# A change to a kernel

A Trainium2 kernel in raw Bass. Each change is traced through the code before it is run; then its result is given, and at the end why.

## The inputs

From the reference program:

~~~python
kernel_name = 'mk_lm_tower_d1_tok_ids1024_r4_bc5884'
~~~

The reference program's inputs, by name, type and shape:

~~~text
x: int32 [128, 128]
L0_tok_weights: float32 [1026, 256]
L0_attn_in_proj_weight: float32 [768, 256]
L0_attn_in_proj_bias: float32 [768]
L0_attn_out_proj_weight: float32 [256, 256]
L0_attn_out_proj_bias: float32 [256]
L0_ffn_router_w: float32 [256, 8]
L0_ffn_w_gate: float32 [8, 256, 128]
L0_ffn_w_up: float32 [8, 256, 128]
L0_ffn_w_down: float32 [8, 128, 256]
L0_ffn_ws_gate: float32 [256, 256]
L0_ffn_ws_up: float32 [256, 256]
L0_ffn_ws_down: float32 [256, 256]
~~~

## The kernel

This version passes the check below. Parts that the changes do not touch are left out, as marked.

~~~python
from contextlib import ExitStack
import concourse.bass as bass
from concourse import mybir
import numpy as np
ALU = mybir.AluOpType
ACT = mybir.ActivationFunctionType
AX = mybir.AxisListType
F32 = mybir.dt.float32
F32R = mybir.dt.float32r
BF16 = mybir.dt.bfloat16
I32 = mybir.dt.int32
U32 = mybir.dt.uint32
P = 128
NB = 128
D = 256
K = D // P
H = 16
HD = D // H
SLOT = 32
QUADS = H // 4
E = 8
# ... lines 22 to 26 left out
NPOS = NB + 1
def even(n):
    return n + n % 2
OFFSET = [sum(even(i + 2) for i in range(b)) for b in range(NB + 1)]
ROWS = OFFSET[NB]
CT = 3
C = CT * P
NC = ROWS // C
assert NC * C == ROWS and NC % 2 == 0
GB = 8
NG = NB // GB
# ... lines 38 to 41 left out
C_ID, C_TRI, C_DIAG, C_IOTA, C_COL, C_OFF, C_HEAD = 0, 128, 192, 448, 576, 704, 832
C_KEEP, C_ALL = 448, 896
W_GU, W_DN, W_O, W_R, W_ALL = 0, 5120, 7680, 8192, 8208
# ... lines 45 to 71 left out
BATCHES = batches()
HOT = 96
EARLY = 9
READY = sum(OFFSET[b0] < C for _, b0, _ in BATCHES)
assert all(g < EARLY for g, b0, _ in BATCHES if OFFSET[b0] < C)
def tower(nc, x, table, consts, rows_of, w_qk, w_v, b_qk, b_v, b_o, w_ffn, out):
    ctx = ExitStack()
    with ctx:
        def sb(name, shape, dt=F32):
            return ctx.enter_context(nc.sbuf_tensor(name, shape, dt))
        def sem(name):
            return ctx.enter_context(nc.semaphore(name))
        biased_dram = nc.dram_tensor("biased_rows", (NPOS, D), F32, kind="Internal").ap()
        rows_dram = nc.dram_tensor("compact_rows", (ROWS, D), F32, kind="Internal").ap()
        psum = ctx.enter_context(nc.psum_tensor("psum", [P, 8, 512], F32))
        bank = [psum[:, i, :] for i in range(8)]
        den = psum[:, 0:4, :].rearrange("p q (h b) -> p (q h) b", b=NB)
# ... lines 89 to 95 left out
        ctxT = sb("ctxT", [P, K, ROWS])
        keep = sb("keep", [P, C_KEEP])
        pos_row = sb("pos_row", [P, NB], U32)
        rows_sb = sb("rows_sb", [P, CT * (NC + 1)], I32)
        table_idx = sb("table_idx", [P, 2, CT], U32)
        out_idx = sb("out_idx", [P, 2, WB], U32)
        vals = sb("vals", [P, NB + D])
        small = sb("small", [P, 192])
# ... lines 104 to 107 left out
        ctx_hi = sb("ctx_hi", [P, K, C], F32R)
        ctx_lo = sb("ctx_lo", [P, K, C], F32R)
        region = sb("region", [P, 10496])
        def part(base, at, *dims):
            n = int(np.prod(dims))
            v = base[:, at:at + n]
            if len(dims) == 1:
                return v
            names = "abcd"[:len(dims)]
            return v.rearrange(f"p ({' '.join(names)}) -> p {' '.join(names)}",
                               **{m: d for m, d in zip(names, dims)})
        ident = keep[:, C_ID:C_ID + P]
        tri = part(keep, C_TRI, E, E)
        diag = keep[0:H, C_DIAG:C_DIAG + D]
        count = vals[:, 0:NB]
        v = vals[:, NB:NB + D]
        ET = part(region, 0, H, P)
        rden = part(region, 2048, 2, H * GB)
        cv = part(region, 2304, 2, GB, D)
        ctxn = part(region, 6400, 2, GB, D)
# ... lines 128 to 131 left out
        xnT = part(region, 3840, K, NPOS + 1)
        qT = part(region, 4100, QUADS, NPOS + 1)
        kT = part(region, 4620, QUADS, NPOS + 1)
        cst = part(region, 5140, C_ALL - C_KEEP)
        b_v_sb = part(region, 5588, D)
        b_o_sb = part(region, 5844, D)
        b_qk_sb = part(region, 6100, 2 * QUADS)
        Es = part(region, 6400, H, NPOS)
        w_v_sb = part(region, 8464, K, D)
        scan = part(region, 8976, 2, 2, NB // 2 + NB)
        x_sb = region[:, 9744:9744 + NB].bitcast(I32)
        pos = part(region, 9872, NB)
        valid = part(region, 10000, NB)
        Qd = part(region, 10128, QUADS, H)
        iota = cst[:, C_IOTA - C_KEEP:C_IOTA - C_KEEP + P]
        col = cst[:, C_COL - C_KEEP:C_COL - C_KEEP + NB]
        off = cst[:, C_OFF - C_KEEP:C_OFF - C_KEEP + NB]
        head_mask = cst[:, C_HEAD - C_KEEP:C_HEAD - C_KEEP + QUADS * H].rearrange("p (g h) -> p g h", g=QUADS)
        flat = ctxT[:, :, :].rearrange("p k r -> p (k r)")
        stage = flat[:, 0:W_ALL]
        onehot = flat[:, W_ALL:W_ALL + P * NB // 2].bitcast(BF16).rearrange("p (b q) -> p b q", b=NB)
# ... lines 153 to 161 stand in the diff
        mv = small[:, 18:24].rearrange("p (t s) -> p t s", s=2)
        rstd = small[:, 24:27]
        veps = small[:, 27:30]
        minus_half = small[:, 30:33]
        smax = small[:, 57:73]
        nmax = small[:, 73:89]
        qmax = small[0:H, 89:90]
# ... lines 169 to 174 stand in the diff
        lmax, lsum, lrec = small[:, 98:101], small[:, 101:104], small[:, 104:107]
        weight = small[:, 107:107 + 2 * CT * E].rearrange("p (b t e) -> p b t e", b=2, t=CT)
        den_more = small[:, 171:187]
        dcount = small[0:H, 155:171]
        Ed = small[0:H, 33:49]
        ones16 = small[0:H, 94:96]
        special = sb("special", [H, D + P + 2])
        Vb = region[0:H, 10192:10192 + D]
        cVb = special[:, 0:D]
        m129 = special[:, 0:D]
        E129 = special[:, D:D + P + 1]
        Vdiag = flat[0:H, W_ALL + P * NB // 2:W_ALL + P * NB // 2 + D]
        ETk = flat[0:H, W_ALL + P * NB // 2 + D:W_ALL + P * NB // 2 + D + P]
        ET129 = sb("ET129", [P, H])
        ld_table, ld_x, ld_const, ld_w, ld_bias, ld_stage, ld_rows = (
            sem(n) for n in ("ld_table", "ld_x", "ld_const", "ld_w", "ld_bias", "ld_stage", "ld_rows"))
        zeroed = sem("zeroed")
        dve_step = sem("dve_step")
        table_var, table_rstd, table_norm, table_biased = (
            sem(n) for n in ("table_var", "table_rstd", "table_norm", "table_biased"))
        biased_stored = sem("biased_stored")
        xnT_ps, xnT_sb, qk_ps, qk_sb, v_ps, v_sb = (
            sem(n) for n in ("xnT_ps", "xnT_sb", "qk_ps", "qk_sb", "v_ps", "v_sb"))
        qd_ready, score_ps, score_max, score_exp = (
            sem(n) for n in ("qd_ready", "score_ps", "score_max", "score_exp"))
        et_ps, et_sb = sem("et_ps"), sem("et_sb")
        pos_ready, hot_dve, hot_pool = sem("pos_ready"), sem("hot_dve"), sem("hot_pool")
        count_ps, count_sb, den_ps = sem("count_ps"), sem("count_sb"), sem("den_ps")
        special_sb = sem("special_sb")
        more_ps, more_sb = sem("more_ps"), sem("more_sb")
        split_act, split_dve, split_pool = sem("split_act"), sem("split_dve"), sem("split_pool")
# ... lines 206 to 212 stand in the diff
        bn_done, veps_done = sem("bn_done"), sem("veps_done")
        xn_done, xT_ps, xhi_done, xlo_done = sem("xn_done"), sem("xT_ps"), sem("xhi_done"), sem("xlo_done")
        router_ps, lmax_done, tanh_done, weight_done = (
            sem("router_ps"), sem("lmax_done"), sem("tanh_done"), sem("weight_done"))
        r_step, r_order = sem("r_step"), sem("r_order")
        gate_done, up_done, silu_done, hid_done = sem("gate_done"), sem("up_done"), sem("silu_done"), sem("hid_done")
        hhi_done, hlo_done, down_done, acc_done, acc_half = (
            sem("hhi_done"), sem("hlo_done"), sem("down_done"), sem("acc_done"), sem("acc_half"))
        passed = sem("passed")
        filled = sem("filled")
        idx_done, gidx_done = sem("idx_done"), sem("gidx_done")
        emb_in, stored_a, stored_b, gathered, gath_free = (
            [sem(f"{n}{i}") for i in range(2)] for n in ("emb_in", "stored_a", "stored_b", "gathered", "gath_free"))
        stored = (stored_a, stored_a, stored_b)
        def after(eng, s, value):
            if not (isinstance(value, int) and value <= 0):
                eng.wait_ge(s, value)
        def after_alone(eng, s, value):
            after(eng, s, value)
# ... lines 232 to 240 stand in the diff
                count[0] += 1
                ins.then_inc(s, 1)
                eng.wait_ge(s, count[0])
            return one
        block = ctx.enter_context(nc.Block())
# ... lines 246 to 253 left out
        def _(sp):
# ... lines 255 to 263 left out
            sp.dma_start(b_v_sb, b_v.to_broadcast([P, D])).then_inc(ld_bias, 16)
            sp.dma_start(b_o_sb, b_o.to_broadcast([P, D])).then_inc(ld_bias, 16)
            sp.dma_start(rows_sb[:, :], rows_of).then_inc(ld_rows, 16)
            sp.dma_start(stage, w_ffn).then_inc(ld_stage, 16)
            sp.wait_ge(ld_const, 32)
            sp.dma_start(rows_dram.rearrange("(p r) d -> p r d", p=P),
                         keep[:, 0:D].unsqueeze(1).to_broadcast([P, ROWS // P, D])).then_inc(filled, 16)
            sp.wait_ge(table_biased, 2)
            sp.dma_start(biased_dram[0:P, :], t2b[:, 0, :]).then_inc(biased_stored, 16)
            sp.dma_start(biased_dram[P:P + 1, :], t2b[0:1, 1, :]).then_inc(biased_stored, 16)
# ... lines 274 to 276 left out
            def store(c, par):
                for t0, t1 in ((0, 2), (2, CT)):
                    after(sp, acc_done, 15 * c + 12 + t1)
                    sp.dma_start(rows_dram[bass.ds(c * C + t0 * P, (t1 - t0) * P), :].rearrange("(t p) d -> p t d", p=P),
                                 acc[:, par, t0:t1]).then_inc(stored[t0][par], 16)
            def write_out(m, par, b0, n):
                after(sp, gathered[par], nth(m, par, 16 * WB) + 16 * n)
                sp.dma_start(out[:, bass.ds(b0, n), :], gath[:, par, 0:n, :]).then_inc(gath_free[par], 16)
# ... lines 285 to 296 left out
            sp.wait_ge(biased_stored, 32)
        @block.tensor
        def _(pe):
            mm = nc.tensor.matmul
# ... lines 301 to 339 left out
            for h in range(H):
                last = nc.tensor.transpose(bank[4 + h // 4][:, (h % 4) * P:(h % 4 + 1) * P], Es[:, h, 0:P], ident)
                if h % 4 == 3:
                    last.then_inc(et_ps, 1)
            nc.tensor.transpose(bank[1][0:H, 0:P], Es[:, :, P], ident).then_inc(et_ps, 1)
            pe.wait_ge(score_exp, 9)
            nc.tensor.transpose(bank[2][:, 0:H], E129[:, 0:P], ident[0:H, 0:H]).then_inc(et_ps, 1)
            pe.wait_ge(pos_ready, 1)
            pe.wait_ge(zeroed, 2)
            for b in range(NB):
                if b % GB == 0:
                    pe.wait_ge(hot_dve if b < HOT else hot_pool, (b % HOT) // GB + 1)
                last = mm(bank[3][:, b:b + 1], onehot[:, b, :], ones_bf, start=True, stop=True)
            last = mm(bank[3][0:H, 256:257], is129.to_broadcast([P, H]), ones_bf, start=True, stop=True)
            last.then_inc(count_ps, 1)
# ... lines 355 to 357 left out
            mm(bank[4][:, 0:H], ETk, dcount, start=True, stop=True).then_inc(more_ps, 1)
            for h in range(H):
                last = mm(den[:, h, :], ET[:, h, :], count, start=True, stop=True)
            last.then_inc(den_ps, 1)
# ... lines 362 to 368 stand in the diff
                    if b1 == NB:
                        pe.wait_ge(last_sb, 1)
                        o = OFFSET[NB] - OFFSET[b0]
                        last = mm(bank[6 + k][:, o - 2:o], m129[:, k * P:(k + 1) * P], ones16, start=True, stop=True)
# ... lines 373 to 402 stand in the diff
            def split3(o, lhs, rhs, start, stop):
                mm(o, lhs[0], rhs[0], start=start, stop=False)
# ... lines 405 to 411 stand in the diff
                elif i == 1:
                    after(pe, r_step, c)
                elif i in (2, 3, 4):
                    after(pe, h2_done, 3 * c + i - 1)
                else:
                    after(pe, xlo_done, 3 * c + i - 4)
            def project(c, par, t):
                after(pe, ctxhi_done, c + 1)
                after(pe, ctxlo_done, c + 1)
                front_free(c, t)
                for k in range(K):
                    lhs = (ctx_hi[:, k, t * P:(t + 1) * P], ctx_lo[:, k, t * P:(t + 1) * P])
                    last = split3(front_bank(c, par, t)[:, 0:D], lhs, (wo_hi[:, k * D:(k + 1) * D], wo_lo[:, k * D:(k + 1) * D]),
                                  k == 0, k == K - 1)
                last.then_inc(proj_done, 1)
            def transpose_x(c, par, t):
                after(pe, xn_done, 3 * c + t + 1)
# ... lines 429 to 435 stand in the diff
                front_free(c, 6)
                o = front_bank(c, par, 6)
                for t in range(CT):
                    cols = slice(t * P, (t + 1) * P)
                    for k in range(K):
                        mm(o[:, t * 16:t * 16 + 16], xT_hi[:, par, k, cols], wr[:, k, :, :].rearrange("p a e -> p (a e)"),
                           start=(k == 0), stop=False)
                    for k in range(K):
                        last = mm(o[:, t * 16:t * 16 + E], xT_lo[:, par, k, cols], wr[:, k, 0, :], start=False, stop=(k == K - 1))
                last.then_inc(router_ps, 1)
            def block_in(c, par, j, which, done, free):
                after(pe, free, 10 * c + j - 1)
                o = bank[2 * (j % 2) + which][:, 0:C]
                for k in range(K):
                    at = ((2 * j + which) * K + k) * P
                    last = split3(o, (wgu_hi[:, at:at + P], wgu_lo[:, at:at + P]), (xT_hi[:, par, k, :], xT_lo[:, par, k, :]),
                                  k == 0, k == K - 1)
# ... lines 453 to 457 left out
            def down(c, par, p, t):
# ... lines 459 to 462 left out
                for e in range(2):
                    j = 2 * p + e
                    slot = (10 * par + j) % 4
                    lhs = (hid_hi[:, slot, t * P:(t + 1) * P], hid_lo[:, slot, t * P:(t + 1) * P])
                    rhs = (wdn_hi[:, j * D:(j + 1) * D], wdn_lo[:, j * D:(j + 1) * D])
                    if p < 4:
                        last = split3(o[:, e * D:(e + 1) * D], lhs, rhs, True, True)
# ... lines 470 to 484 stand in the diff
                for p in range(5):
                    ahead = [[], [lambda: project(nxt, npar, 0), lambda: project(nxt, npar, 1)],
                             [lambda: project(nxt, npar, 2)],
                             [lambda: transpose_x(nxt, npar, 0), lambda: transpose_x(nxt, npar, 1)],
# ... lines 489 to 506 left out
            for t in range(CT):
                down(NC - 1, 1, 4, t)
        @block.scalar
        def _(act):
            A = nc.scalar.activation
            act.wait_ge(xnT_ps, 1)
            A(xnT, bank[0][:, 0:K * (NPOS + 1)].rearrange("p (k n) -> p k n", k=K), ACT.Copy).then_inc(xnT_sb, 1)
            act.wait_ge(ld_bias, 48)
            for i in range(2 * QUADS):
                act.wait_ge(qk_ps, i // 2 + 1)
                dst = (qT if i < QUADS else kT)[:, i % QUADS, :]
                N1 = NPOS + 1
                A(dst, bank[1 + i // 2][:, (i % 2) * N1:(i % 2 + 1) * N1], ACT.Identity,
                  bias=b_qk_sb[:, i:i + 1]).then_inc(qk_sb, 1)
            for i in range(8):
                act.wait_ge(score_max, i + 1)
                for j in range(2):
                    h = 4 * (2 * (i // 4) + j) + i % 4
                    last = A(Es[:, h, :], bank[i][:, j * NPOS:(j + 1) * NPOS], ACT.Exp, bias=nmax[:, h:h + 1], scale=SCALE)
# ... lines 526 to 531 stand in the diff
            act.wait_ge(et_ps, 5)
            A(ETk, bank[1][0:H, 0:P], ACT.Copy).then_inc(et_sb, 1)
            act.wait_ge(et_ps, 6)
            A(ET129[:, :], bank[2][:, 0:H], ACT.Copy).then_inc(et_sb, 1)
            act.wait_ge(ld_stage, 16)
            A(wgu_hi[:, :], stage[:, W_GU:W_DN], ACT.Copy).then_inc(split_act, 1)
            A(wdn_hi[:, :], stage[:, W_DN:W_O], ACT.Copy).then_inc(split_act, 1)
            A(wo_hi[:, :], stage[:, W_O:W_R], ACT.Copy).then_inc(split_act, 1)
            A(wr[:, :, 0, :], stage[:, W_R:W_ALL].rearrange("p (k e) -> p k e", k=K), ACT.Copy).then_inc(split_act, 1)
# ... lines 541 to 543 left out
            def cv_part(g):
                after(act, unit_ps, QUADS * (g - 1))
                for i in range(5):
                    last = A(cv[:, g % 2, i, :], v, ACT.Copy, scale=count[:, GB * g + i:GB * g + i + 1])
                last.then_inc(cv_act, 1)
            act.wait_ge(score_ps, 9)
            act.wait_ge(biased_stored, 32)
            act.wait_ge(special_sb, 1)
            cv_part(0)
            cv_part(1)
# ... lines 554 to 577 stand in the diff
                A(xT_hi[:, par, :, t * P:(t + 1) * P], front_bank(c, par, 3 + t)[:, 0:D].rearrange("p (k n) -> p k n", k=K),
                  ACT.Copy).then_inc(xhi_done, 1)
            def tanh_half(c):
                after(act, lmax_done, c + 1)
                A(logit[:, 3, :], logit[:, 2, :], ACT.Tanh, scale=0.5).then_inc(tanh_done, 1)
            def silu(c, j):
                n = 10 * c + j
                after(act, gate_done, n + 1)
                after(act, hid_done, n - 1)
                A(sg[:, j % 2, :], bank[2 * (j % 2)][:, 0:C], ACT.Silu).then_inc(silu_done, 1)
            def hid_high(c, par, j):
                after(act, hid_done, 10 * c + j + 1)
                after(act, down_done, 15 * c + 3 * ((j - 4) // 2 + 1))
# ... lines 591 to 596 stand in the diff
                for p in range(5):
                    silu(c, 2 * p)
                    hid_high(c, par, 2 * p)
                    if p == 0:
                        tanh_half(c)
# ... lines 602 to 611 left out
        def _(dve):
            V = nc.vector
            link = follow(dve, dve_step, [0])
# ... lines 615 to 622 left out
            V.tensor_scalar(veps[:, 0:2], mv[:, 0:2, 1], EPS, None, ALU.add).then_inc(table_var, 1)
            dve.wait_ge(table_rstd, 1)
            for t in range(2):
                V.tensor_scalar(t2n[:, t, :], t2[:, t, :], mv[:, t, 0:1], rstd[:, t:t + 1],
                                ALU.subtract, ALU.mult).then_inc(table_norm, 1)
            dve.wait_ge(ld_bias, 48)
            for t in range(2):
                V.tensor_tensor(t2b[:, t, :], t2[:, t, :], b_o_sb, ALU.add).then_inc(table_biased, 1)
# ... lines 631 to 635 left out
            src, step = 0, 1
            while step < NB:
                link(V.tensor_tensor(scan[:, 1 - src, :, Z:], scan[:, src, :, Z:], scan[:, src, :, Z - step:Z + NB - step], ALU.max))
                src, step = 1 - src, 2 * step
# ... lines 640 to 644 left out
            V.tensor_scalar(is129, pos[:, NB - 1:NB], float(NPOS), None, ALU.is_equal).then_inc(pos_ready, 1)
            def hots(i):
                cols = slice(GB * i, GB * (i + 1))
                V.tensor_tensor(onehot[:, cols, :], iota.unsqueeze(1).to_broadcast([P, GB, P]),
                                pos[:, cols].unsqueeze(2).to_broadcast([P, GB, P]), ALU.is_equal).then_inc(hot_dve, 1)
# ... lines 650 to 652 left out
            V.tensor_tensor(v, bank[5][:, 0:D], b_v_sb, ALU.add).then_inc(v_sb, 1)
            V.tensor_tensor(Vb, bank[5][0:H, D:2 * D], b_v_sb[0:H, :], ALU.add).then_inc(v_sb, 1)
            dve.wait_ge(qk_sb, 8)
            V.tensor_tensor(Qd, head_mask, qT[:, :, P:P + 1].to_broadcast([P, QUADS, H]), ALU.mult).then_inc(qd_ready, 1)
            for i in range(8):
# ... lines 658 to 660 left out
                V.tensor_scalar(nmax[:, h0:h0 + 5:4], smax[:, h0:h0 + 5:4], -SCALE, None, ALU.mult).then_inc(score_max, 1)
            dve.wait_ge(score_ps, 9)
            link(V.tensor_reduce(qmax, bank[0][0:H, 0:NPOS], axis=AX.X, op=ALU.max))
            V.tensor_scalar(qmax, qmax, -SCALE, None, ALU.mult).then_inc(score_max, 1)
            for i in range(2, HOT // GB):
                hots(i)
            dve.wait_ge(count_ps, 1)
            V.tensor_copy(count, bank[3][:, 0:NB]).then_inc(count_sb, 1)
            V.tensor_copy(c129, bank[3][0:H, 256:257]).then_inc(count_sb, 1)
# ... lines 670 to 672 left out
            V.tensor_scalar(dcount, keep[0:H, C_ID:C_ID + H], c129, None, ALU.mult)
            V.tensor_scalar(Ed, keep[0:H, C_ID:C_ID + H], E129[:, P:P + 1], None, ALU.mult)
            link(V.tensor_scalar(cVb, Vb, c129, None, ALU.mult))
            V.tensor_tensor(Vdiag, cVb, diag, ALU.mult).then_inc(special_sb, 1)
            dve.wait_ge(split_act, 4)
            V.tensor_tensor(wdn_lo[:, :], stage[:, W_DN:W_O], wdn_hi[:, :].bitcast(F32), ALU.subtract).then_inc(split_dve, 1)
            V.tensor_tensor(wo_lo[:, :], stage[:, W_O:W_R], wo_hi[:, :].bitcast(F32), ALU.subtract).then_inc(split_dve, 1)
            V.tensor_tensor(wr[:, :, 1, :], stage[:, W_R:W_ALL].rearrange("p (k e) -> p k e", k=K),
                            wr[:, :, 0, :].bitcast(F32), ALU.subtract).then_inc(split_dve, 1)
# ... lines 682 to 726 stand in the diff
                after_alone(dve, stats_done, 3 * (c + 1))
                for t in range(CT):
                    last = V.bn_aggr(mv[:, t, :], stats[:, t, :])
                last.then_inc(bn_done, 1)
                after(dve, bn_done, c + 1)
                V.tensor_scalar(veps, mv[:, :, 1], EPS, None, ALU.add).then_inc(veps_done, 1)
            def normalise(c, par):
# ... lines 734 to 746 stand in the diff
            def softmax_in(c, par):
                after(dve, router_ps, c + 1)
                ps = front_bank(c, par, 6)[:, 0:CT * 16].rearrange("p (t a e) -> p t a e", a=2, e=E)
                V.tensor_copy(L[0], ps[:, :, 1, :]).then_inc(r_order, 1)
                after(dve, r_order, R * c + 1)
                V.tensor_tensor(L[1], ps[:, :, 0, :], L[0], ALU.add).then_inc(r_step, 1)
                after(dve, r_step, c + 1)
                V.tensor_reduce(lmax, L[1], axis=AX.X, op=ALU.max).then_inc(r_order, 1)
                after(dve, r_order, R * c + 2)
                V.tensor_tensor(L[2], L[1], lmax.unsqueeze(2).to_broadcast([P, CT, E]), ALU.subtract).then_inc(lmax_done, 1)
            def softmax_out(c, par):
                mine = L[1].unsqueeze(3).to_broadcast([P, CT, E, E])
                other = L[1].unsqueeze(2).to_broadcast([P, CT, E, E])
                V.tensor_tensor(G[0], other, mine, ALU.is_equal).then_inc(r_order, 1)
                after(dve, r_order, R * c + 3)
                V.tensor_tensor(G[0], G[0], tri.unsqueeze(1).to_broadcast([P, CT, E, E]), ALU.mult)
                V.tensor_tensor(G[1], other, mine, ALU.is_gt).then_inc(r_order, 1)
                after(dve, r_order, R * c + 4)
                V.tensor_tensor(G[0], G[0], G[1], ALU.add).then_inc(r_order, 1)
                after(dve, r_order, R * c + 5)
                V.tensor_reduce(L[4], G[0], axis=AX.X, op=ALU.add).then_inc(r_order, 1)
                after(dve, tanh_done, c + 1)
                V.tensor_scalar(L[5], L[3], -1.0, 1.0, ALU.mult, ALU.add).then_inc(r_order, 1)
                after(dve, r_order, R * c + 7)
                V.reciprocal(L[5], L[5]).then_inc(r_order, 1)
                after(dve, r_order, R * c + 8)
                V.scalar_tensor_tensor(L[3], L[3], 1.0, L[5], ALU.add, ALU.mult).then_inc(r_order, 1)
                after(dve, r_order, R * c + 9)
                V.tensor_reduce(lsum, L[3], axis=AX.X, op=ALU.add).then_inc(r_order, 1)
                after(dve, r_order, R * c + 10)
                V.reciprocal(lrec, lsum)
                V.scalar_tensor_tensor(L[5], L[4], TOP - 0.5, L[3], ALU.is_lt, ALU.mult).then_inc(r_order, 1)
                after(dve, r_order, R * c + 11)
                V.tensor_tensor(weight[:, par], L[5], lrec.unsqueeze(2).to_broadcast([P, CT, E]), ALU.mult).then_inc(weight_done, 1)
            def hidden(c, j):
# ... lines 782 to 786 left out
                V.tensor_tensor(hid[:, j % 2, :], bank[2 * (j % 2) + 1][:, 0:C], sg[:, j % 2, :], ALU.mult).then_inc(hid_done, 1)
            def add_experts(c, par, p, t):
# ... lines 789 to 791 left out
                a = acc[:, par, t, :]
                after(dve, acc_done, 15 * c + U - 2)
                if p < 4:
                    if p == 0:
                        after(dve, weight_done, c + 1)
                    w = weight[:, par, t, :]
                    V.scalar_tensor_tensor(a, b[:, 0:D], w[:, 2 * p:2 * p + 1], a, ALU.mult, ALU.add).then_inc(acc_half, 1)
                    after(dve, acc_half, 12 * c + U + 1)
# ... lines 800 to 813 stand in the diff
                for p in range(5):
                    def back(t):
                        if p > 0:
                            add_experts(c, par, p - 1, t)
# ... lines 818 to 820 left out
                    if p == 1 and not last:
                        residual(nxt, npar, 0)
                    if p == 2 and not last:
                        residual(nxt, npar, 2)
                        variance(nxt)
                    if p == 3 and not last:
                        x_low(nxt, npar, 0)
                    if p == 4 and not last:
                        x_low(nxt, npar, 2)
# ... lines 830 to 841 left out
                    if p == 2 and not last:
                        normalise(nxt, npar)
            all_chunks(dve, chunk)
            for t in range(CT):
                add_experts(NC - 1, 1, 4, t)
        @block.gpsimd
        def _(pool):
            G = nc.gpsimd
            G.memset(t2[:, 1, :], 0.0).then_inc(zeroed, 1)
            G.memset(minus_half, -0.5)
            G.memset(ones2, 1.0)
            G.memset(ones_bf, 1.0)
            G.memset(scan[:, :, :, 0:NB // 2], 0.0).then_inc(zeroed, 1)
            pool.wait_ge(zeroed, 2)
            pool.wait_ge(table_var, 1)
            G.tensor_tensor(rstd[:, 0:2], veps[:, 0:2], minus_half[:, 0:2], ALU.pow).then_inc(table_rstd, 1)
            pool.wait_ge(pos_ready, 1)
            for i in range((NB - HOT) // GB):
                for b in range(HOT + GB * i, HOT + GB * (i + 1)):
                    last = G.tensor_scalar(onehot[:, b, :], iota, pos[:, b:b + 1], None, ALU.is_equal)
# ... lines 862 to 869 stand in the diff
            pool.wait_ge(special_sb, 1)
            for g in range(NG):
                after(pool, unit_ps, QUADS * (g - 1))
# ... lines 873 to 889 stand in the diff
                        after(pool, gath_free[par], nth(m, par, 16) + 16)
                        G.tensor_copy(out_idx[:, par, 0:n], pos_row[:, bass.ds(b0, n)]).then_inc(gidx_done, 1)
                        after_alone(pool, gidx_done, m + 1)
                    G.indirect_dma_start(out=gath[:, par, i, :], out_offset=None, in_=rows_dram[:, :],
                                         in_offset=bass.IndirectOffsetOnAxis(ap=out_idx[:, par, i:i + 1], axis=0)
                                         ).then_inc(gathered[par], 16)
                return step
            def hid_low(c, par, j):
# ... lines 898 to 916 stand in the diff
                result = gather(c - 1, 1 - par, (c - 1) * WB, n)
                for j in range(FB):
                    hid_low(c, par, j)
                    if not last:
                        if j < CT:
                            rows(j)
                        if j == 0:
                            ctx_low(c + 1)
                        if j == 4:
                            inverse_std(c + 1)
# ... lines 927 to 932 left out
            for par in range(2):
                pool.wait_ge(stored_a[par], 16 * (NC // 2))
                pool.wait_ge(stored_b[par], 16 * (NC // 2))
                pool.wait_ge(emb_in[par], 16 * CT * len(range(par, NC + 1, 2)))
# ... lines 937 to 974 left out
~~~

## The check

Each version is built for the chip and then run in the instruction-level simulator with its race detector on. The run must end, and the outputs must be finite and agree with the reference within bounds. A version can fail by a data race, a semaphore race, a deadlock, NaN or inf, wrong values, a read of memory that it has not written, or a refusal by the build. The simulator fills memory that was never written with NaN and refuses most reads of bytes that still belong to an earlier tile. The race detector takes semaphore waits and drains, with what follows from them, as order. Queue order serves between TensorE's matmuls and transposes, except in the row-tile case below; on another engine it does not order a compute instruction's write after an earlier compute instruction's read, whatever the distance. It also counts as data races, when nothing orders them, two engines on one PSUM bank and 32-partition quadrant, reads included; two matmuls from different row tiles of one tiling mode into one bank and quadrant; and two Pool instructions in which different Q7 cores both read or both write the same 16 partitions, the cores being counted from each operand's start partition. A wait on an engine's compute instruction covers its earlier compute instructions. Most reads of SBUF or PSUM bytes last written under another tensor's name are refused, padding included.

## Change 1, to the kernel above

~~~diff
--- before.py
+++ after.py
@@ -153,9 +153,13 @@
         hid = part(region, 0, 2, C)
         sg = part(region, 2 * C, 2, C)
         xn = part(region, 4 * C, CT, D)
-        emb = part(region, 2304, 2, CT, D)
-        acc = part(region, 3840, 2, CT, D)
+        rows_acc = part(region, 2304, 2, 2, CT, D)
+        emb, acc = rows_acc[:, :, 0], rows_acc[:, :, 1]
         gath = part(region, 6400, 2, WB, D)
+        first_at = ROWS - CT * D
+        assert first_at >= OFFSET[GB * (NG - 1)]
+        emb_first = ctxT[:, 0, first_at:].rearrange("p (t d) -> p t d", d=D)
+        xn_first = ctxT[:, 1, first_at:].rearrange("p (t d) -> p t d", d=D)
         logit = part(region, 5376, 6, CT * E)
         cmp = part(region, 5520, 2, CT * E * E)
         stats = small[:, 0:18].rearrange("p (t s) -> p t s", s=6)
@@ -169,6 +173,7 @@
         e129 = small[0:H, 90:91]
         c129 = small[0:H, 91:92]
         rden129 = small[0:H, 92:93]
+        warm = small[:, 93:94]
         ones2 = small[:, 94:96]
         ones_bf = small[:, 96:97].bitcast(BF16)[:, 0:1]
         is129 = small[:, 97:98].bitcast(BF16)[:, 0:1]
@@ -206,7 +211,7 @@
         cv_act, cv_pool = sem("cv_act"), sem("cv_pool")
         unit_ps, unit_norm, rden_ready = sem("unit_ps"), sem("unit_norm"), sem("rden_ready")
         tr_ps = [sem("tr_ps0"), sem("tr_ps1")]
-        tr_act, tr_dve = sem("tr_act"), sem("tr_dve")
+        tr_out = sem("tr_out")
         last_ps, last_sb = sem("last_ps"), sem("last_sb")
         ctxhi_done, ctxlo_done = sem("ctxhi_done"), sem("ctxlo_done")
         proj_done, h2_done, stats_done, rstd_done = sem("proj_done"), sem("h2_done"), sem("stats_done"), sem("rstd_done")
@@ -232,9 +237,11 @@
             eng.sem_inc(passed, 1)
         def nth(c, par, each):
             return (each // 2) * (c - par)
+        def first_chunk(c):
+            return isinstance(c, int) and c == 0
         def front_bank(c, par, i):
-            if isinstance(c, int) and c == 0:
-                return bank[(1, 2, 3, 1, 2, 3, 4)[i]]
+            if first_chunk(c):
+                return bank[(1, 2, 3, 1, 2, 3, 1)[i]]
             return bank[6 + (par + i) % 2]
         def follow(eng, s, count):
             def one(ins):
@@ -362,7 +369,7 @@
             def transposes(g):
                 def step(n, b0, b1, k):
                     pe.wait_ge(unit_norm, QUADS * (g + 1))
-                    after(pe, (tr_act, tr_dve)[k], n)
+                    after(pe, tr_out, K * n + k - 1)
                     for b in range(b0, b1):
                         o = OFFSET[b] - OFFSET[b0]
                         last = nc.tensor.transpose(bank[6 + k][:, o:o + P], ctxn[:, g % 2, b - GB * g, k * P:(k + 1) * P], ident)
@@ -373,30 +380,6 @@
                     last.then_inc(tr_ps[k], 1)
                 return [lambda n=n, b0=b0, b1=b1, k=k: step(n, b0, b1, k)
                         for n, (gg, b0, b1) in enumerate(BATCHES) if gg == g for k in range(K)]
-            pe.wait_ge(more_sb, 1)
-            for g in range(NG):
-                pe.wait_ge(cv_act, g + 1)
-                pe.wait_ge(cv_pool, g + 1)
-                work = transposes(g - 1) if g else []
-                for q in range(QUADS):
-                    u = QUADS * g + q
-                    after(pe, unit_norm, u - 1)
-                    for i in range(4):
-                        h = 4 * q + i
-                        o = bank[4 + u % 2][:, i * P:(i + 1) * P].rearrange("p (b d) -> p b d", b=GB)
-                        whole = g < NG - 1
-                        last = mm(o, ET[:, h, :], cv[:, g % 2, :, h * HD:(h + 1) * HD], start=True, stop=whole)
-                        if not whole:
-                            last = mm(o[:, GB - 1, :], ETk, Vdiag[:, h * HD:(h + 1) * HD], start=False, stop=True)
-                    last.then_inc(unit_ps, 1)
-                    if work:
-                        work.pop(0)()
-                assert not work
-            pe.wait_ge(rden_ready, NG)
-            mm(bank[0][0:H, 0:D], ET129[:, :], cv[:, (NG - 1) % 2, GB - 1, :], start=True, stop=False)
-            mm(bank[0][0:H, 0:D], Ed, cVb, start=False, stop=True)
-            mm(bank[0][0:H, D:D + 1], ET129[:, :], count[:, NB - 1:NB], start=True, stop=False)
-            mm(bank[0][0:H, D:D + 1], Ed, c129, start=False, stop=True).then_inc(last_ps, 1)
             pe.wait_ge(split_act, 4)
             pe.wait_ge(split_dve, 3)
             pe.wait_ge(split_pool, 1)
@@ -405,7 +388,7 @@
                 mm(o, lhs[0], rhs[1], start=False, stop=False)
                 return mm(o, lhs[1], rhs[0], start=False, stop=stop)
             def front_free(c, i):
-                if isinstance(c, int) and c == 0:
+                if first_chunk(c):
                     return
                 if i == 0:
                     after(pe, xlo_done, 3 * c - 1)
@@ -429,7 +412,7 @@
                 front_free(c, 3 + t)
                 o = front_bank(c, par, 3 + t)
                 for k in range(K):
-                    last = nc.tensor.transpose(o[:, k * P:(k + 1) * P], xn[:, t, k * P:(k + 1) * P], ident)
+                    last = nc.tensor.transpose(o[:, k * P:(k + 1) * P], (xn_first if first_chunk(c) else xn)[:, t, k * P:(k + 1) * P], ident)
                 last.then_inc(xT_ps, 1)
             def route(c, par):
                 after(pe, xlo_done, 3 * (c + 1))
@@ -470,15 +453,38 @@
                     else:
                         last = split3(o[:, 0:D], lhs, rhs, e == 0, e == 1)
                 last.then_inc(down_done, 1)
+            pe.wait_ge(more_sb, 1)
+            for g in range(NG):
+                pe.wait_ge(cv_act, g + 1)
+                pe.wait_ge(cv_pool, g + 1)
+                work = transposes(g - 1) if g else []
+                for q in range(QUADS):
+                    u = QUADS * g + q
+                    after(pe, unit_norm, u - 1)
+                    for i in range(4):
+                        h = 4 * q + i
+                        o = bank[4 + u % 2][:, i * P:(i + 1) * P].rearrange("p (b d) -> p b d", b=GB)
+                        whole = g < NG - 1
+                        last = mm(o, ET[:, h, :], cv[:, g % 2, :, h * HD:(h + 1) * HD], start=True, stop=whole)
+                        if not whole:
+                            last = mm(o[:, GB - 1, :], ETk, Vdiag[:, h * HD:(h + 1) * HD], start=False, stop=True)
+                    last.then_inc(unit_ps, 1)
+                    if g == NG - 1 and q < CT:
+                        pe.wait_ge(rden_ready, NG)
+                        project(0, 0, q)
+                    if work:
+                        work.pop(0)()
+                assert not work
+            mm(bank[0][0:H, 0:D], ET129[:, :], cv[:, (NG - 1) % 2, GB - 1, :], start=True, stop=False)
+            mm(bank[0][0:H, 0:D], Ed, cVb, start=False, stop=True)
+            mm(bank[0][0:H, D:D + 1], ET129[:, :], count[:, NB - 1:NB], start=True, stop=False)
+            mm(bank[0][0:H, D:D + 1], Ed, c129, start=False, stop=True).then_inc(last_ps, 1)
             for t in range(CT):
-                project(0, 0, t)
+                transpose_x(0, 0, t)
             for step in transposes(NG - 1):
                 step()
-            for t in range(CT):
-                transpose_x(0, 0, t)
             route(0, 0)
-            pe.wait_ge(tr_act, len(BATCHES))
-            pe.wait_ge(tr_dve, len(BATCHES))
+            pe.wait_ge(tr_out, K * len(BATCHES))
             def chunk(c, par, first=False, last=False):
                 nxt, npar = c + 1, 1 - par
                 after(pe, xlo_done, 3 * (c + 1))
@@ -526,6 +532,7 @@
                 last.then_inc(score_exp, 1)
             act.wait_ge(score_max, 9)
             A(E129, bank[0][0:H, 0:NPOS], ACT.Exp, bias=qmax, scale=SCALE).then_inc(score_exp, 1)
+            A(warm, ident[:, 0:1], ACT.Silu)
             for i in range(4):
                 act.wait_ge(et_ps, i + 1)
                 A(ET[:, 4 * i:4 * i + 4, :].rearrange("p h q -> p (h q)"), bank[4 + i][:, :], ACT.Copy).then_inc(et_sb, 1)
@@ -554,24 +561,24 @@
             def ctx_high(c):
                 after(act, proj_done, 3 * c)
                 A(ctx_hi[:, :, :], ctxT[:, :, bass.ds(c * C, C)], ACT.Copy).then_inc(ctxhi_done, 1)
-            for g in range(NG):
+            def columns_out(g):
+                for n, (gg, b0, b1) in enumerate(BATCHES):
+                    if gg == g:
+                        for k in range(K):
+                            act.wait_ge(tr_ps[k], n + 1)
+                            if n == 0 and k == 0:
+                                act.wait_ge(split_dve, 3)
+                                act.wait_ge(split_pool, 1)
+                                act.wait_ge(split_act, 4)
+                                act.wait_ge(count_ps, 1)
+                            A(ctxT[:, k, OFFSET[b0]:OFFSET[b1]], bank[6 + k][:, 0:OFFSET[b1] - OFFSET[b0]], ACT.Copy).then_inc(tr_out, 1)
+            for g in range(NG - 1):
                 if g + 2 < NG:
                     cv_part(g + 2)
-                for n, (gg, b0, b1) in enumerate(BATCHES):
-                    if gg == g:
-                        act.wait_ge(tr_ps[0], n + 1)
-                        if n == 0:
-                            act.wait_ge(split_dve, 3)
-                            act.wait_ge(split_pool, 1)
-                            act.wait_ge(split_act, 4)
-                            act.wait_ge(count_ps, 1)
-                        A(ctxT[:, 0, OFFSET[b0]:OFFSET[b1]], bank[6][:, 0:OFFSET[b1] - OFFSET[b0]], ACT.Copy).then_inc(tr_act, 1)
+                columns_out(g)
                 if g == EARLY:
-                    act.wait_ge(tr_dve, READY)
-                    act.wait_ge(tr_act, READY)
+                    act.wait_ge(tr_out, K * READY)
                     ctx_high(0)
-            act.wait_ge(tr_act, len(BATCHES))
-            act.wait_ge(tr_dve, len(BATCHES))
             def x_high(c, par, t):
                 after(act, xT_ps, 3 * c + t + 1)
                 after(act, up_done, 10 * (c - 1))
@@ -591,6 +598,8 @@
                 A(hid_hi[:, (10 * par + j) % 4, :], hid[:, j % 2, :], ACT.Copy).then_inc(hhi_done, 1)
             for t in range(CT):
                 x_high(0, 0, t)
+            columns_out(NG - 1)
+            act.wait_ge(tr_out, K * len(BATCHES))
             def chunk(c, par, first=False, last=False):
                 if not last:
                     ctx_high(c + 1)
@@ -682,45 +691,11 @@
             dve.wait_ge(more_ps, 1)
             V.tensor_copy(den_more, bank[4][:, 0:H]).then_inc(more_sb, 1)
             dve.wait_ge(more_sb, 1)
-            def columns_out(g, i):
-                mine = [(n, b0, b1) for n, (gg, b0, b1) in enumerate(BATCHES) if gg == g]
-                if i < len(mine):
-                    n, b0, b1 = mine[i]
-                    dve.wait_ge(tr_ps[1], n + 1)
-                    if n == 0:
-                        dve.wait_ge(split_dve, 3)
-                        dve.wait_ge(split_pool, 1)
-                        dve.wait_ge(count_ps, 1)
-                    V.tensor_copy(ctxT[:, 1, OFFSET[b0]:OFFSET[b1]], bank[7][:, 0:OFFSET[b1] - OFFSET[b0]]).then_inc(tr_dve, 1)
-            dve.wait_ge(den_ps, 1)
-            for g in range(NG):
-                if g == NG - 1:
-                    link(V.tensor_tensor(den[:, :, NB - 1], den[:, :, NB - 1], den_more, ALU.add))
-                V.reciprocal(rden[:, g % 2, :].rearrange("p (h b) -> p h b", b=GB),
-                             den[:, :, GB * g:GB * (g + 1)]).then_inc(rden_ready, 1)
-                dve.wait_ge(rden_ready, g + 1)
-                for q in range(QUADS):
-                    u = QUADS * g + q
-                    dve.wait_ge(unit_ps, u + 1)
-                    if q == 0 and g >= 2:
-                        for k in range(K):
-                            dve.wait_ge(tr_ps[k], sum(gg <= g - 2 for gg, _, _ in BATCHES))
-                    V.tensor_tensor(
-                        ctxn[:, g % 2, :, q * 4 * HD:(q + 1) * 4 * HD].rearrange("p b (h d) -> p h b d", h=4),
-                        bank[4 + u % 2].rearrange("p (h b d) -> p h b d", h=4, b=GB),
-                        rden[:, g % 2, q * 4 * GB:(q + 1) * 4 * GB].rearrange("p (h b) -> p h b", h=4).unsqueeze(3)
-                        .to_broadcast([P, 4, GB, HD]), ALU.mult).then_inc(unit_norm, 1)
-                    if q == 2:
-                        columns_out(g - 1, 0)
-                columns_out(g - 1, 1)
-            dve.wait_ge(last_ps, 1)
-            link(V.reciprocal(rden129, bank[0][0:H, D:D + 1]))
-            V.scalar_tensor_tensor(m129, bank[0][0:H, 0:D], rden129, diag, ALU.mult, ALU.mult).then_inc(last_sb, 1)
             def residual(c, par, t):
                 after(dve, proj_done, 3 * c + t + 1)
                 after(dve, emb_in[par], nth(c, par, 16 * CT) + 16 * CT)
                 after(dve, stored[t][par], nth(c, par, 16))
-                V.tensor_tensor(acc[:, par, t, :], front_bank(c, par, t)[:, 0:D], emb[:, par, t, :], ALU.add).then_inc(h2_done, 1)
+                V.tensor_tensor(acc[:, par, t, :], front_bank(c, par, t)[:, 0:D], (emb_first if first_chunk(c) else emb[:, par])[:, t, :], ALU.add).then_inc(h2_done, 1)
                 after(dve, h2_done, 3 * c + t + 1)
                 V.bn_stats(stats[:, t, :], acc[:, par, t, :]).then_inc(stats_done, 1)
             def variance(c):
@@ -734,13 +709,44 @@
                 after(dve, rstd_done, c + 1)
                 after(dve, xT_ps, 3 * c)
                 for t in range(CT):
-                    V.tensor_scalar(xn[:, t, :], acc[:, par, t, :], mv[:, t, 0:1], rstd[:, t:t + 1],
+                    V.tensor_scalar((xn_first if first_chunk(c) else xn)[:, t, :], acc[:, par, t, :], mv[:, t, 0:1], rstd[:, t:t + 1],
                                     ALU.subtract, ALU.mult).then_inc(xn_done, 1)
             def x_low(c, par, t):
                 after(dve, xhi_done, 3 * c + t + 1)
                 cols = slice(t * P, (t + 1) * P)
                 V.tensor_tensor(xT_lo[:, par, :, cols], front_bank(c, par, 3 + t)[:, 0:D].rearrange("p (k n) -> p k n", k=K),
                                 xT_hi[:, par, :, cols].bitcast(F32), ALU.subtract).then_inc(xlo_done, 1)
+            def sums_inverse(g):
+                if g == NG - 1:
+                    link(V.tensor_tensor(den[:, :, NB - 1], den[:, :, NB - 1], den_more, ALU.add))
+                V.reciprocal(rden[:, g % 2, :].rearrange("p (h b) -> p h b", b=GB),
+                             den[:, :, GB * g:GB * (g + 1)]).then_inc(rden_ready, 1)
+            dve.wait_ge(den_ps, 1)
+            sums_inverse(0)
+            for g in range(NG):
+                dve.wait_ge(rden_ready, g + 1)
+                for q in range(QUADS):
+                    u = QUADS * g + q
+                    dve.wait_ge(unit_ps, u + 1)
+                    if q == 0 and g >= 2:
+                        for k in range(K):
+                            dve.wait_ge(tr_ps[k], sum(gg <= g - 2 for gg, _, _ in BATCHES))
+                    V.tensor_tensor(
+                        ctxn[:, g % 2, :, q * 4 * HD:(q + 1) * 4 * HD].rearrange("p b (h d) -> p h b d", h=4),
+                        bank[4 + u % 2].rearrange("p (h b d) -> p h b d", h=4, b=GB),
+                        rden[:, g % 2, q * 4 * GB:(q + 1) * 4 * GB].rearrange("p (h b) -> p h b", h=4).unsqueeze(3)
+                        .to_broadcast([P, 4, GB, HD]), ALU.mult).then_inc(unit_norm, 1)
+                    if q == 1 and g < NG - 1:
+                        sums_inverse(g + 1)
+                    if g == NG - 1 and q < CT:
+                        residual(0, 0, q)
+            variance(0)
+            dve.wait_ge(last_ps, 1)
+            link(V.reciprocal(rden129, bank[0][0:H, D:D + 1]))
+            V.scalar_tensor_tensor(m129, bank[0][0:H, 0:D], rden129, diag, ALU.mult, ALU.mult).then_inc(last_sb, 1)
+            normalise(0, 0)
+            for t in range(CT):
+                x_low(0, 0, t)
             L = [logit[:, i, :].rearrange("p (t e) -> p t e", e=E) for i in range(6)]
             G = [cmp[:, i, :].rearrange("p (t i j) -> p t i j", i=E, j=E) for i in range(2)]
             R = 11
@@ -800,14 +806,6 @@
                     V.scalar_tensor_tensor(a, b[:, D:2 * D], w[:, 2 * p + 1:2 * p + 2], a, ALU.mult, ALU.add).then_inc(acc_done, 1)
                 else:
                     V.tensor_tensor(a, b[:, 0:D], a, ALU.add).then_inc(acc_done, 1)
-            for t in range(CT):
-                residual(0, 0, t)
-            variance(0)
-            columns_out(NG - 1, 0)
-            columns_out(NG - 1, 1)
-            normalise(0, 0)
-            for t in range(CT):
-                x_low(0, 0, t)
             softmax_in(0, 0)
             def chunk(c, par, first=False, last=False):
                 nxt, npar = c + 1, 1 - par
@@ -862,8 +860,22 @@
                 last.then_inc(hot_pool, 1)
             pool.wait_ge(split_act, 1)
             G.tensor_tensor(wgu_lo[:, :], stage[:, W_GU:W_DN], wgu_hi[:, :].bitcast(F32), ALU.subtract).then_inc(split_pool, 1)
-            pool.wait_ge(biased_stored, 32)
-            pool.wait_ge(ld_rows, 16)
+            def fetch_rows(c, par):
+                def step(t):
+                    if t == 0:
+                        after(pool, h2_done, 3 * (c - 1))
+                        G.tensor_copy(table_idx[:, par, :], rows_sb[:, bass.ds(CT * c, CT)].bitcast(U32)).then_inc(idx_done, 1)
+                        after_alone(pool, idx_done, c + 1)
+                    G.indirect_dma_start(out=(emb_first if first_chunk(c) else emb[:, par])[:, t, :], out_offset=None, in_=biased_dram[:, :],
+                                         in_offset=bass.IndirectOffsetOnAxis(ap=table_idx[:, par, t:t + 1], axis=0)
+                                         ).then_inc(emb_in[par], 16)
+                return step
+            def inverse_std(c):
+                after(pool, veps_done, c + 1)
+                G.tensor_tensor(rstd, veps, minus_half, ALU.pow).then_inc(rstd_done, 1)
+            def ctx_low(c):
+                after(pool, ctxhi_done, c + 1)
+                G.tensor_tensor(ctx_lo[:, :, :], ctxT[:, :, bass.ds(c * C, C)], ctx_hi[:, :, :].bitcast(F32), ALU.subtract).then_inc(ctxlo_done, 1)
             pool.wait_ge(count_sb, 2)
             pool.wait_ge(v_sb, 1)
             pool.wait_ge(score_ps, 9)
@@ -873,17 +885,19 @@
                 for i in range(5, GB):
                     last = G.tensor_scalar(cv[:, g % 2, i, :], v, count[:, GB * g + i:GB * g + i + 1], None, ALU.mult)
                 last.then_inc(cv_pool, 1)
-            after(pool, unit_ps, QUADS * (NG - 1))
-            def fetch_rows(c, par):
-                def step(t):
-                    if t == 0:
-                        after(pool, h2_done, 3 * (c - 1))
-                        G.tensor_copy(table_idx[:, par, :], rows_sb[:, bass.ds(CT * c, CT)].bitcast(U32)).then_inc(idx_done, 1)
-                        after_alone(pool, idx_done, c + 1)
-                    G.indirect_dma_start(out=emb[:, par, t, :], out_offset=None, in_=biased_dram[:, :],
-                                         in_offset=bass.IndirectOffsetOnAxis(ap=table_idx[:, par, t:t + 1], axis=0)
-                                         ).then_inc(emb_in[par], 16)
-                return step
+                if g == 2:
+                    pool.wait_ge(biased_stored, 32)
+                    pool.wait_ge(ld_rows, 16)
+                    pool.wait_ge(split_act, 4)
+                    pool.wait_ge(split_dve, 3)
+                    for t in range(CT):
+                        fetch_rows(0, 0)(t)
+            ctx_low(0)
+            inverse_std(0)
+            pool.wait_ge(last_ps, 1)
+            for t in range(CT):
+                fetch_rows(1, 1)(t)
+            pool.wait_ge(tr_out, K * len(BATCHES))
             def gather(m, par, b0, n):
                 def step(i):
                     if i == 0:
@@ -898,19 +912,6 @@
                 after(pool, hhi_done, 10 * c + j + 1)
                 slot = (10 * par + j) % 4
                 G.tensor_tensor(hid_lo[:, slot, :], hid[:, j % 2, :], hid_hi[:, slot, :].bitcast(F32), ALU.subtract).then_inc(hlo_done, 1)
-            def inverse_std(c):
-                after(pool, veps_done, c + 1)
-                G.tensor_tensor(rstd, veps, minus_half, ALU.pow).then_inc(rstd_done, 1)
-            def ctx_low(c):
-                after(pool, ctxhi_done, c + 1)
-                G.tensor_tensor(ctx_lo[:, :, :], ctxT[:, :, bass.ds(c * C, C)], ctx_hi[:, :, :].bitcast(F32), ALU.subtract).then_inc(ctxlo_done, 1)
-            for c in range(2):
-                for t in range(CT):
-                    fetch_rows(c, c)(t)
-            ctx_low(0)
-            inverse_std(0)
-            pool.wait_ge(tr_act, len(BATCHES))
-            pool.wait_ge(tr_dve, len(BATCHES))
             def chunk(c, par, first=False, last=False):
                 rows = fetch_rows(c + 2, par)
                 n = 0 if first else REST - (c - 1) * WB if last else WB
~~~

### Trace

1. The hunks in order.
   - `emb`/`acc` become slices of `rows_acc` (region 2304..5376); `emb_first`/`xn_first` lie in `ctxT`.
   - `warm = small[:, 93:94]`.
   - `tr_act`/`tr_dve` become `tr_out`.
   - `front_bank` for chunk 0 changes its router entry (i = 6) from bank 4 to bank 1.
   - PE waits, `transpose_x` and the unit loop are reordered; `project(0, 0, q)` runs inside g = 15.
   - ACT gets a warm Silu and both halves of `columns_out`.
   - DVE gets `sums_inverse` one group ahead and `residual(0, 0, q)` in g = 15.
   - Pool fetches chunk 0's rows at g = 2 and chunk 1's after `last_ps`; its `biased_stored` wait moves from before the cv loop to g = 2.

2. Sizes. ROWS is the sum of 4k+6 for k = 0..63, which is 8448. `first_at` = 7680 and OFFSET[120] = 7440, so the assert holds. `emb_first` is flat 7680..8448, over `stage` W_O/W_R and the first `onehot` columns. `xn_first` is flat 16128..16896, over the `onehot` tail, `Vdiag` 16400..16656 and `ETk` 16656..16784.

3. Is `emb_first` written too early? Pool has waited `split_act` 4, `split_dve` 3 and `count_sb` 2 (hence `count_ps`), so the readers of `stage` and `onehot` are finished. Groups 0..14 write only columns below 7440. Closed. `xn_first` is written after `dve.wait_ge(last_ps, 1)`, which follows every ETk/Vdiag matmul. `columns_out(15)` overwrites both after three `x_high` calls, whose `xT_ps` 3 implies `xn_done` 3 and the residual reads. Closed.

4. `tr_out`: step (n, k) waits for 2n+k-1. Copy (n-1, k) is increment 2(n-1)+k+1, the same number. For n = 0 nothing is awaited; for the last batch the count fits as well. ACT alone increments, so a wait has one source. `K * READY` covers both halves of the early columns.

5. `rden` slots: `sums_inverse(g+1)` at q = 1 writes slot (g+1)%2, last read by DVE's norm of unit 4g-1. DVE has waited `unit_ps` 4g+2; PE issued unit 4g+1 after `unit_norm` 4g, which covers unit 4g-1. At g = 14, q = 1, that is unit 55, covered by `unit_norm` 56. DVE queue order is not needed.

6. Banks 1..3 hold `den`. `project(0, 0, q)` is preceded by `pe.wait_ge(rden_ready, NG)`, and the sixteenth reciprocal is the last `den` read. `acc[:, 0]` is region 3072..3840, inside cv[0]; group 14 was its last user, and `unit_ps` 61 at g = 15 covers that. `emb[:, 1]` (3840..4608) is fetched after `last_ps`, hence after the last cv[1] read. Closed.

7. Deadlock? PE at g = 15 needs `ctxlo_done` 1: Pool's `ctx_low(0)` follows its cv parts and ACT's `ctx_high(0)` at g = 9. DVE's residual q needs `proj_done` q+1, which PE issues right after unit q. PE then does the `last_ps` matmuls, and `transpose_x` waits `xn_done`; Pool's `inverse_std(0)` needs only `variance(0)`. ACT's `x_high` precedes `columns_out(15)`; of ACT's work, PE's first transposes of group 15 wait only for group 14's copies. No cycle.

8. Warm Silu: ACT reads `ident`, already used by PE before `xnT_ps`, and `small` column 93 lies between `rden129` (92) and `ones2` (94). Nothing reads it. Legal.

9. Removed early wait on Pool: `pool.wait_ge(biased_stored, 32)` stood before cv parts 0 and 1. Pool writes cv[0, 5..7], region 3584..4352, after `special_sb` only. SP's DMA reads `t2b`, whose place is in left-out lines. ACT's own `biased_stored` wait directly before `cv_part(0)` suggests `t2b` lies in the cv range. If it reaches 3584, Pool's write is unordered with that DMA read. This stays possible, not shown.

10. Router bank. `route(0, 0)` now writes `front_bank(0, 0, 6)` = bank 1, columns 0..47, all partitions. Before it, `xlo_done` 3 frees bank 1 from the x transposes, so the write is sound. Its readers are DVE's `V.tensor_copy(L[0], ps[:, :, 1, :])` and `V.tensor_tensor(L[1], ps[:, :, 0, :], ...)`, the second raising `r_step` to 1.

11. What next writes bank 1? PE after `route(0, 0)` waits `tr_out` for all batches, which is ACT's work. `chunk` waits `xlo_done` 3(c+1) = 3, already met, and the `for p` line follows at once. `block_in` uses `bank[2 * (j % 2) + which]`: j = 0 with which = 0 gives bank 0, with which = 1 gives bank 1, columns 0..383. Its guard is `after(pe, free, 10 * c + j - 1)`, which at c = 0, j = 0 is -1, so nothing is waited.

12. Could some other chain order it? `r_step` is awaited by PE only in `front_free` with i = 1, for `project(nxt, npar, 1)` in the p = 1 `ahead` list, after p = 0's first blocks. `tr_out` comes from ACT, whose `x_high` and `columns_out` wait on `xT_ps` and `tr_ps`, never on the softmax. `xlo_done` 3 comes before `softmax_in` on DVE and so does not cover it. With bank 4, the next writer would be an expert down-product, which needs `hidden`, issued after `softmax_in` on DVE; that chain closed the read. Bank 1 has no such chain for the up product. For c = 1 and later the router uses bank 6 or 7, so only chunk 0 is exposed. The call lines in 489..506 are left out; none of the printed ones waits for `r_step` there.

13. Consequence: PE's write to bank 1 meets DVE's reads on all quadrants without order. The Trainium skill's PSUM page says two engines on one bank and quadrant at once collide, and the check counts the unordered pair itself. The gate product in bank 0 may take long enough for the values to survive, but that elapsed time is not order.

14. Weighing: the bank-1 pair is unordered on every schedule on the printed lines; the Pool/`t2b` pair would come earlier in time and is the same kind of fault, though its address is unseen. The slot, counter and deadlock checks close. A data race report is the forecast.

Verdict before the run: it fails with a data race (chance of passing: 12 in 100).

### Result

The version failed with a data race.

~~~text
RaceCondition: Single-core race (core 0)
WRITE(region) without proper synchronization with prior op READ(region) that updates biased_stored to 32, but this WRITE only waited on biased_stored >= 0. The prior op is SDMA packets on HWDGE queue of SP (qSPDynamicHW) engines 0 (#14 on engine 0).
Prior Instruction I-69 :  SP DMACopy out=[dt.float32@biased_rows_set+32768:[[256, 1], [1, 256]]] in=[dt.float32@region_set+3584:[[10496, 1], [1, 256]]] queue=qSPDynamicHW mode=Copy oob_is_err=True cce_op=AluOpType.bypass single_packet=False ant_dge_precooked=True  update:S[biased_stored]+=16
Current Instruction I-4617 :  PL TensorScalarPtr wait:S[special_sb]>=1 out=[dt.float32@region_set+3584:[[10496, 128], [1, 256]]] in=[dt.float32@vals_set+128:[[384, 128], [1, 256]], dt.float32@vals_set+5:[[384, 128], [1, 1]]] op0=AluOpType.mult reverse0=False op1=AluOpType.bypass reverse1=False apply_transpose=False is_tensor_scalar_addr=False is_scalar_tensor_tensor=False is_tensor_tensor_scan=False negate_second_output=False 
~~~

## Trying a fix

Step 9 found it: SP's DMA I-69 reads `t2b` at region 3584 and raises `biased_stored` to 32; Pool's I-4617, `cv[0, 5]`, overwrites it after only `special_sb`. The wait belongs before the loop. Steps 10 to 13 give the unordered bank 1 reuse, mended by bank 4.

~~~diff
--- before.py
+++ after.py
@@ -242,5 +242,5 @@
         def front_bank(c, par, i):
             if first_chunk(c):
-                return bank[(1, 2, 3, 1, 2, 3, 1)[i]]
+                return bank[(1, 2, 3, 1, 2, 3, 4)[i]]
             return bank[6 + (par + i) % 2]
         def follow(eng, s, count):
@@ -881,4 +881,5 @@
             pool.wait_ge(score_ps, 9)
             pool.wait_ge(special_sb, 1)
+            pool.wait_ge(biased_stored, 32)
             for g in range(NG):
                 after(pool, unit_ps, QUADS * (g - 1))
@@ -887,5 +888,4 @@
                 last.then_inc(cv_pool, 1)
                 if g == 2:
-                    pool.wait_ge(biased_stored, 32)
                     pool.wait_ge(ld_rows, 16)
                     pool.wait_ge(split_act, 4)
~~~

Pool's first `cv` write now follows both `t2b` reads, and SP's stores depend on no `cv` part, so no cycle arises. Bank 4 is free at `route(0, 0)`: group 15's transposes have waited for `unit_norm` 64. Its next writer is likely a down product, ordered after `softmax_in` through `hidden`. The wait still precedes `fetch_rows(0, 0)`. The remaining risk is an overlap or wait in left-out lines that the first race hid. Chance of passing: 85 in 100.

The patched version passed the check.

The run confirms the patched version under the check, though it was not run on a chip. The restored wait cures the reported race, and gives up the overlap of Pool's `cv` parts 0 and 1 with the stores. Part 2 was already behind them, since it waits for `unit_ps` 4, which needs ACT's part 0 and so ACT's `biased_stored` wait. No run tested the bank 4 hunk alone; it rests on left-out `block_in` calls and a guessed next writer. "After only `special_sb`" is false: Pool also waits for `score_ps` 9, among others, though none covers the store.

## Why change 1 failed

Before the change, `pool.wait_ge(biased_stored, 32)` stood ahead of the whole `cv` loop and so covered group 0. The rule comes from the Trainium skill's DMA page: only the full completion increment shows that a DMA is done. ACT's own wait does not help here, as Pool's part 0 does not wait for ACT's `cv_part(0)`. A chip has the same open window: if the store is late, row 128 of `biased_dram` takes `cv` data.

The trace in hindsight. The forecast was right, but the verdict rested on another pair. Step 9 named the reported one and left it "possible, not shown", since `t2b`'s place is in left-out lines; the message settles it.

Step 9's "after `special_sb` only" is false: Pool also waits `count_sb` 2, `v_sb` 1 and `score_ps` 9, none of which covers the store.

Steps 10 to 13 blame `front_bank(0, 0, 6)` = bank 1. The message does not show that pair, and the patched version does not have it, as it restores bank 4. The fault is likely real on the printed guards, though `block_in`'s call sites and the down-product's bank, on which step 12's bank 4 chain rests, are left out. Step 13's gate-product timing is a guess.

To carry over. When a wait on a DMA store's completion is moved later on one engine, list every access that the old place ordered and the new one does not, on that engine and on those it signals. Compare the writes with the store's source, and the reads and writes with its destination. An overlap is safe only if something else still orders it; the same wait on another engine counts only where the access waits for work behind it.
